# Reordering the tail of the software-pipelined schedule: attention output, first norm, last FFN blocks and next-batch V projections

A Trainium2 kernel in raw Bass, reviewed for correctness before it was run.

## The reference

~~~python
import numpy as np
import jax
import jax.numpy as jnp
def _softmax(x, axis=-1):
    return jax.nn.softmax(x, axis=axis)
def _gelu(x):
    return jax.nn.gelu(x, approximate=True)
def _silu(x):
    return jax.nn.silu(x)
def _sigmoid(x):
    return jax.nn.sigmoid(x)
def _layernorm(x, axis=-1, eps=1e-05):
    m = jnp.mean(x, axis=axis, keepdims=True)
    v = jnp.var(x, axis=axis, keepdims=True)
    return (x - m) / jnp.sqrt(v + eps)
def _scatter_add(tgt, idx, src, axis=0):
    return tgt.at[idx].add(src)
def _segment_sum(src, seg, n):
    return jax.ops.segment_sum(src, seg, n)
kernel_name = 'mk_decoder_postln_d1_seqx_r4_fd9e85'
def setup_inputs(seed: int=0):
    np.random.seed(seed)
    _w = jnp.asarray
    def _rec_inputs():
        import jax
        import jax.numpy as jnp
        _rk = jax.random.key(seed)
        x = 7.22e-05 + 1 * jax.random.normal(jax.random.fold_in(_rk, 1), (32, 256, 256), jnp.float32)
        _lenS = 256 - jax.random.randint(jax.random.fold_in(_rk, 7), (32,), 0, max(1, 256 // 4) + 1, jnp.int32)
        _lenS2 = 77 - jax.random.randint(jax.random.fold_in(_rk, 8), (32,), 0, max(1, 77 // 4) + 1, jnp.int32)
        _ctx_1024P = jax.random.normal(jax.random.fold_in(_rk, 11), (32, 16, 256), jnp.float32)
        _ctx_1024c = jax.random.dirichlet(jax.random.fold_in(_rk, 511), 0.3 * jnp.ones((16,), jnp.float32), (32, 77))
        _ctx_1024t = jnp.einsum('bsk,bkd->bsd', _ctx_1024c, _ctx_1024P)
        _ctx_1024t = _ctx_1024t * jax.lax.rsqrt(jnp.mean(jnp.square(_ctx_1024t)) + 1e-12) * 0.953939
        ctx_1024 = -1.81876e-05 + 0.999925 * (_ctx_1024t + 0.3 * jax.random.normal(jax.random.fold_in(_rk, 611), (32, 77, 256), jnp.float32))
        _validS = jnp.arange(256)[None, :] < _lenS[:, None]
        _validS2 = jnp.arange(77)[None, :] < _lenS2[:, None]
        _causal = jnp.tril(jnp.ones((256, 256), dtype=bool))
        mask_BxS2xS_ik0 = jnp.where(jnp.broadcast_to(_validS[:, None, :], (32, 77, 256)), 0, 1).astype(jnp.int32)
        return (x, ctx_1024, mask_BxS2xS_ik0)
    x, ctx_1024, mask_BxS2xS_ik0 = _rec_inputs()
    def _L0_attn_setup():
        import jax, jax.numpy as jnp
        import numpy as np
        D_MODEL = 256
        N_HEADS = 16
        D_HEAD = 64
        GROUP_SIZE = 2
        N_GROUPS = N_HEADS // GROUP_SIZE
        key = jax.random.key(seed)
        k1, k2, k3, k4, k5 = jax.random.split(key, 5)
        def xavier(k, shape):
            fan_in, fan_out = (shape[0], int(np.prod(shape[1:])))
            bound = float(np.sqrt(6.0 / (fan_in + fan_out)))
            return jax.random.uniform(k, shape, jnp.float32, -bound, bound)
        return {'resid': jax.random.normal(k1, (2, 512, D_MODEL), jnp.float32), 'W_Q': xavier(k2, (D_MODEL, N_HEADS, D_HEAD)), 'W_K': xavier(k3, (D_MODEL, N_GROUPS, D_HEAD)), 'W_V': xavier(k4, (D_MODEL, N_GROUPS, D_HEAD)), 'W_out': xavier(k5, (D_HEAD, N_HEADS, D_MODEL)), 'b_out': jnp.zeros((D_MODEL,), jnp.float32)}
    _L0_attn_all = _L0_attn_setup()
    _L0_attn_in = {k: v for k, v in _L0_attn_all.items() if k in ('W_Q', 'W_K', 'W_V', 'W_out', 'b_out')}
    del _L0_attn_all
    def _L0_xattn_setup():
        import jax, jax.numpy as jnp
        import numpy as np
        B, T, V, C = (32, 64, 250, 256)
        H, DH = (8, 64)
        INNER = H * DH
        K = 5
        SCALE = DH ** (-0.5)
        def layer_norm(x, w, b, eps=1e-05):
            mu = jnp.mean(x, axis=-1, keepdims=True)
            var = jnp.mean(jnp.square(x - mu), axis=-1, keepdims=True)
            return (x - mu) * jax.lax.rsqrt(var + eps) * w + b
        key = jax.random.key(seed)
        ks = jax.random.split(key, 8)
        x = jax.random.normal(ks[0], (B, T, C), dtype=jnp.float32)
        vision = jax.random.normal(ks[1], (B, V, C), dtype=jnp.float32)
        idx = jax.random.randint(ks[2], (B, T, K), 0, V)
        mask = jnp.zeros((B, V, T), jnp.int32)
        mask = mask.at[jnp.arange(B)[:, None, None], idx, jnp.arange(T)[None, :, None]].set(1)
        Wq = jax.random.normal(ks[3], (C, INNER), dtype=jnp.float32) * 0.02
        Wkv = jax.random.normal(ks[4], (C, 2 * INNER), dtype=jnp.float32) * 0.02
        Wout = jax.random.normal(ks[5], (INNER, C), dtype=jnp.float32) * 0.02
        return {'x': x, 'vision': vision, 'ln_w': jnp.ones((C,), jnp.float32), 'ln_b': jnp.zeros((C,), jnp.float32), 'Wq': Wq, 'Wkv': Wkv, 'Wout': Wout, 'attention_mask': mask, 'num_support': K}
    _L0_xattn_all = _L0_xattn_setup()
    _L0_xattn_in = {k: v for k, v in _L0_xattn_all.items() if k in ('ln_w', 'ln_b', 'Wq', 'Wkv', 'Wout')}
    del _L0_xattn_all
    def _L0_ffn_setup():
        import jax, jax.numpy as jnp
        import numpy as np
        DIM = 256
        HIDDEN = 768
        SCALE = 1.0 / 127.0
        def _dequant(w_int, dtype):
            return w_int.astype(dtype) * jnp.asarray(SCALE, dtype)
        key = jax.random.key(seed)
        k_x, k_g, k_u, k_d = jax.random.split(key, 4)
        x = jax.random.normal(k_x, (4, 512, DIM), dtype=jnp.float32)
        w_gate = jax.random.randint(k_g, (HIDDEN, DIM), -127, 128, dtype=jnp.int32)
        w_up = jax.random.randint(k_u, (HIDDEN, DIM), -127, 128, dtype=jnp.int32)
        w_down = jax.random.randint(k_d, (DIM, HIDDEN), -127, 128, dtype=jnp.int32)
        return {'x': x, 'w_gate': w_gate, 'w_up': w_up, 'w_down': w_down}
    _L0_ffn_all = _L0_ffn_setup()
    _L0_ffn_in = {k: v for k, v in _L0_ffn_all.items() if k in ('w_gate', 'w_up', 'w_down')}
    del _L0_ffn_all
    return {'x': x, 'ctx_1024': ctx_1024, 'mask_BxS2xS_ik0': mask_BxS2xS_ik0, 'L0_attn_W_Q': _L0_attn_in['W_Q'], 'L0_attn_W_K': _L0_attn_in['W_K'], 'L0_attn_W_V': _L0_attn_in['W_V'], 'L0_attn_W_out': _L0_attn_in['W_out'], 'L0_attn_b_out': _L0_attn_in['b_out'], 'L0_xattn_ln_w': _L0_xattn_in['ln_w'], 'L0_xattn_ln_b': _L0_xattn_in['ln_b'], 'L0_xattn_Wq': _L0_xattn_in['Wq'], 'L0_xattn_Wkv': _L0_xattn_in['Wkv'], 'L0_xattn_Wout': _L0_xattn_in['Wout'], 'L0_ffn_w_gate': _L0_ffn_in['w_gate'], 'L0_ffn_w_up': _L0_ffn_in['w_up'], 'L0_ffn_w_down': _L0_ffn_in['w_down']}
def reference(x, ctx_1024, mask_BxS2xS_ik0, L0_attn_W_Q, L0_attn_W_K, L0_attn_W_V, L0_attn_W_out, L0_attn_b_out, L0_xattn_ln_w, L0_xattn_ln_b, L0_xattn_Wq, L0_xattn_Wkv, L0_xattn_Wout, L0_ffn_w_gate, L0_ffn_w_up, L0_ffn_w_down):
    import jax
    import jax.numpy as jnp
    def _L0_attn_ref(resid, W_Q, W_K, W_V, W_out, b_out):
        import jax, jax.numpy as jnp
        import numpy as np
        D_MODEL = 256
        N_HEADS = 16
        D_HEAD = 64
        GROUP_SIZE = 2
        N_GROUPS = N_HEADS // GROUP_SIZE
        batch, seq, _ = resid.shape
        q = jnp.einsum('bsd,dhe->bshe', resid, W_Q)
        q = q.reshape(batch, seq, N_GROUPS, GROUP_SIZE, D_HEAD)
        k = jnp.einsum('bsd,dge->bsge', resid, W_K)
        v = jnp.einsum('bsd,dge->bsge', resid, W_V)
        scores = jnp.einsum('bqgre,bkge->bgrqk', q, k) / jnp.sqrt(jnp.float32(D_HEAD))
        causal_mask = jnp.triu(jnp.ones((seq, seq), bool), k=1)
        scores = jnp.where(causal_mask, jnp.float32(-1000000.0), scores)
        probs = jax.nn.softmax(scores, axis=-1)
        z = jnp.einsum('bgrqk,bkge->bqgre', probs, v)
        z = z.reshape(batch, seq, N_HEADS, D_HEAD)
        out = jnp.einsum('bshe,ehd->bsd', z, W_out) + b_out
        return out
    def _L0_xattn_ref(x, vision, ln_w, ln_b, Wq, Wkv, Wout, attention_mask, num_support):
        import jax, jax.numpy as jnp
        import numpy as np
        B, T, V, C = (32, 64, 250, 256)
        H, DH = (8, 64)
        INNER = H * DH
        K = 5
        SCALE = DH ** (-0.5)
        def layer_norm(x, w, b, eps=1e-05):
            mu = jnp.mean(x, axis=-1, keepdims=True)
            var = jnp.mean(jnp.square(x - mu), axis=-1, keepdims=True)
            return (x - mu) * jax.lax.rsqrt(var + eps) * w + b
        Bb, Tt, Cc = x.shape
        Vv = vision.shape[1]
        am_t = jnp.transpose(attention_mask, (0, 2, 1))
        idxs = jnp.where(am_t != 0, jnp.arange(Vv, dtype=jnp.int32), Vv)
        padded = -jax.lax.top_k(-idxs, num_support)[0]
        vision_pad = jnp.concatenate([vision, jnp.zeros((Bb, 1, Cc), vision.dtype)], axis=1)
        vg = vision_pad[jnp.arange(Bb)[:, None, None], padded]
        valid = padded != Vv
        xn = layer_norm(x, ln_w, ln_b)
        q = jnp.einsum('btc,ce->bte', xn, Wq) * SCALE
        kv = jnp.einsum('btkc,ce->btke', vg, Wkv)
        k, v = jnp.split(kv, 2, axis=-1)
        qh = q.reshape(Bb, Tt, H, DH)
        kh = k.reshape(Bb, Tt, num_support, H, DH)
        vh = v.reshape(Bb, Tt, num_support, H, DH)
        sim = jnp.einsum('bthd,btkhd->bthk', qh, kh)
        sim = sim + jnp.where(valid, 0.0, -10000.0)[:, :, None, :]
        attn = jax.nn.softmax(sim, axis=-1)
        attn = attn * valid[:, :, None, :].astype(attn.dtype)
        out = jnp.einsum('bthk,btkhd->bthd', attn, vh).reshape(Bb, Tt, INNER)
        return jnp.einsum('bte,ec->btc', out, Wout)
    def _L0_ffn_ref(x, w_gate, w_up, w_down):
        import jax, jax.numpy as jnp
        import numpy as np
        DIM = 256
        HIDDEN = 768
        SCALE = 1.0 / 127.0
        def _dequant(w_int, dtype):
            return w_int.astype(dtype) * jnp.asarray(SCALE, dtype)
        wg = _dequant(w_gate, x.dtype)
        wu = _dequant(w_up, x.dtype)
        wd = _dequant(w_down, x.dtype)
        gate = jnp.einsum('bsd,hd->bsh', x, wg)
        up = jnp.einsum('bsd,hd->bsh', x, wu)
        h = jax.nn.silu(gate) * up
        return jnp.einsum('bsh,dh->bsd', h, wd)
    x = _layernorm(x + _L0_attn_ref(x, L0_attn_W_Q, L0_attn_W_K, L0_attn_W_V, L0_attn_W_out, L0_attn_b_out), axis=-1)
    x = _layernorm(x + _L0_xattn_ref(x, ctx_1024, L0_xattn_ln_w, L0_xattn_ln_b, L0_xattn_Wq, L0_xattn_Wkv, L0_xattn_Wout, mask_BxS2xS_ik0, 5), axis=-1)
    x = _layernorm(x + _L0_ffn_ref(x, L0_ffn_w_gate, L0_ffn_w_up, L0_ffn_w_down), axis=-1)
    return x
_drawn_inputs = setup_inputs
def setup_inputs(seed=0):
    import zlib
    import numpy as np
    out = dict(_drawn_inputs(seed))
    spreads = {'L0_attn_b_out': (0.0, 0.1), 'L0_xattn_ln_w': (1.0, 0.6), 'L0_xattn_ln_b': (0.0, 2.0)}
    factors = {'L0_xattn_Wq': 8.0}
    for name, (base, spread) in spreads.items():
        noise = np.random.default_rng([zlib.crc32(name.encode()), seed]).standard_normal(out[name].shape)
        drawn = base * np.exp(spread * noise) if base else spread * noise
        out[name] = jnp.asarray(drawn.astype(out[name].dtype))
    for name, factor in factors.items():
        out[name] = (out[name] * factor).astype(out[name].dtype)
    return out
~~~

## The kernel before

This version passed the check below.

Parts that the change does not touch are left out, as marked.

~~~python
from contextlib import ExitStack
import concourse.bass as bass
from concourse import mybir
F32 = mybir.dt.float32
F32R = mybir.dt.float32r
I32 = mybir.dt.int32
ALU = mybir.AluOpType
ACT = mybir.ActivationFunctionType
AX_X = mybir.AxisListType.X
P = 128
EPS = 1e-5
NEG = -1e30
PAD_BIAS = -10000.0
TOP = 5
QUANT = 1.0 / 127.0
class Signal:
    def __init__(self, nc, ctx, name, per_batch, unit=1):
        self.sem = ctx.enter_context(nc.semaphore(name))
        self.per_batch = per_batch
        self.unit = unit
    def at(self, batch, count):
        value = (batch * self.per_batch + count) * self.unit
        return max(value, 0) if isinstance(value, int) else value
class Chain:
    def __init__(self, nc, ctx, name, per_batch):
        self.sem = ctx.enter_context(nc.semaphore(name))
        self.per_batch = per_batch
        self.n = 0
    def begin(self):
        self.n = 0
    def next(self):
        self.n += 1
        return self.sem
    def so_far(self, batch):
        return batch * self.per_batch + self.n
    def end(self):
        assert self.n == self.per_batch, (self.n, self.per_batch)
T_LAG, P_LAG = 2, 3
SEQUENCE = [
    ["S", "rXK", "rT10", "rT11"],
    ["S", "aQ2", "rXV"],
    ["T", "S", "rXQ0", "rXQ1"],
    ["T", "S", "rSIM00", "rSIM01", "P", "aQ3"],
    ["T", "S", "rSIM10", "rSIM11", "P"],
    ["T", "S", "rT200", "rT201", "P"],
    ["T", "S", "rXPV0", "rT210", "rT211", "P"],
    ["T", "S", "rXPV1", "P", "nQ0"],
    ["T", "nK0", "rXOUT", "P", "nQ1"],
    ["T", "nK1", "rT30", "rT31", "P", "rFFN0", "rFFN1"],
    ["P", "rFFN2", "rFFN3", "nV0", "rDOWN0", "rFFN4", "rFFN5", "aOUT", "nV1", "rDOWN1"],
]
BANKS = 3
class Phase:
    def __init__(self, b, parts, turn):
        self.b, self.rb, self.turn = b, b - 1, turn
        self.attn, self.rest, self.next = "a" in parts, "r" in parts, "n" in parts
        names = [n for step in SEQUENCE for n in step if n[0] in parts]
        assert len(names) % BANKS == 0
        self.turns = len(names) // BANKS
        self.index = {n: i for i, n in enumerate(names)}
    def step(self, i):
        pair = {"S": i, "T": i - T_LAG, "P": i - P_LAG}
        return [(n, pair.get(n)) for n in SEQUENCE[i] if n in self.index or (n in pair and self.attn)]
    def bank(self, name):
        return self.index[name] % BANKS
    def full(self, name):
        return self.turn * BANKS + self.index[name] + 1
    def read(self, *names, before=None):
        counts = {}
        for name in names + (before,) * (before is not None):
            turns = self.index[name] // BANKS + (name != before)
            counts[self.bank(name)] = max(turns, counts.get(self.bank(name), 0))
        return [(bank, self.turn + turns) for bank, turns in counts.items()]
def decoder_layer(nc, x, xT, ctxT, maskT, wq, wk, wv, wo, b_out, ln_w, ln_b, xwq, xwkv, xwo, wg, wu, wd, out):
    B, S, D = x.shape
    V = ctxT.shape[2]
    KD = D // P
    T = S // P
    HE = wq.shape[1]
    KE = wk.shape[1]
    E = 64
    NP = HE // P
    NJ = KE // P
    XE = xwq.shape[1]
    XP = XE // P
    XH = XE // E
    HID = wg.shape[1]
    KH = HID // P
    SCALE = E ** -0.5
    NORMS = 4
    PAIR = T * S + T * P
    def phases(eng, body):
        start = Phase(-1, "n", 0)
        first = Phase(0, "an", start.turns)
        full = Phase(1, "arn", start.turns + first.turns)
        last = Phase(B - 1, "ar", full.turn + (B - 2) * full.turns)
        end = Phase(B, "r", last.turn + last.turns)
        body(start)
        body(first)
        with eng.Fori(1, B - 1) as b:
            body(Phase(b, "arn", b * full.turns + (full.turn - full.turns)))
        body(last)
        body(end)
    with ExitStack() as ctx:
        def sb(name, shape, dt=F32):
            return ctx.enter_context(nc.sbuf_tensor(name, shape, dt))
        def signal(name, per_batch, unit=1):
            return Signal(nc, ctx, name, per_batch, unit)
        def halves(name, shape):
            return sb(name + "_hi", shape, F32R), sb(name + "_lo", shape, F32R)
        wq_s = halves("wq", [P, KD, HE])
        wk_s = halves("wk", [P, KD, KE])
        wv_s = halves("wv", [P, KD, KE])
        wo_s = halves("wo", [P, NP, D])
        xwq_s = halves("xwq", [P, KD, XE])
        xwk = sb("xwk", [P, KD, XE])
        xwv_s = halves("xwv", [P, KD, XE])
        xwo_s = halves("xwo", [P, XP, D])
        wg_s = halves("wg", [P, KD, HID])
        wu_s = halves("wu", [P, KD, HID])
        wd_s = halves("wd", [P, KH, D])
        lnw = sb("lnw", [P, KD])
        lnb = sb("lnb", [P, KD])
        bias = sb("bias", [P, D])
        ident = sb("ident", [P, P])
        causal = sb("causal", [P, S])
        ones = sb("ones", [P, V])
        minus_half = sb("minus_half", [P, T])
        eps = sb("eps", [P, T])
        x_in = sb("x_in", [P, T, D])
        xT_in = sb("xT_in", [P, KD, S])
        xT_s = halves("xTs", [P, KD, S])
        QT = sb("QT", [P, 2, 2, S])
        KB = sb("KB", [P, NJ, 2, S])
        Vt = sb("Vt", [P, T, KE])
        SM = sb("SM", [P, 2, PAIR])
        least = sb("least", [P, 2, 4])
        total = sb("total", [P, 2, 4])
        PT = sb("PT", [P, 2, PAIR])
        Z_s = halves("Z", [P, NP, S])
        X = sb("X", [P, T, D])
        XN = sb("XN", [P, T * D])
        XN_t = XN[:, :].rearrange("p (t d) -> p t d", t=T)
        Y = sb("Y", [P, T, D])
        NT_s = halves("NT", [P, KD, S])
        stats = sb("stats", [P, NORMS, T, 6])
        moments = sb("moments", [P, NORMS, T, 2])
        var = sb("var", [P, NORMS, T])
        rstd = sb("rstd", [P, NORMS, T])
        ctx_in = sb("ctx_in", [P, KD, P])
        ctx_s = halves("ctxs", [P, KD, P])
        mask_in = sb("mask_in", [P, T, V], I32)
        allowed = sb("allowed", [P, T, V])
        taken = sb("taken", [P, T, V])
        count = sb("count", [P, T, 2])
        pad_bias = sb("pad_bias", [P, T])
        KX = sb("KX", [P, XP, 2 * V])
        VX = sb("VX", [P, XE])
        SX = sb("SX", [P, XH, V])
        PX = sb("PX", [P, XH, P])
        pmax = sb("pmax", [P, 3, XH])
        den = sb("den", [P, 2, XH])
        QX = sb("QX", [P, XH * P])
        QX_q = QX[:, :].rearrange("p (c s) -> p c s", c=XP)
        QX_p = QX[:, :].rearrange("p (h s) -> p h s", h=XH)
        G = sb("G", [P, 2, S])
        H_s = halves("H", [P, KH // 2, S])
        ZX_s = [z[:, NP - XP:NP, :] for z in Z_s]
        stage = [PX[:, :, :].rearrange("p h s -> p (h s)"), QX[:, :]]
        def bank(name):
            return ctx.enter_context(nc.psum_tensor(name, [P, 512], F32))
        gen = [bank(f"gen{i}") for i in range(BANKS)]
        s_ps = [bank(f"s_ps{i}") for i in range(2)]
        pt_ps = [bank(f"pt_ps{i}") for i in range(2)]
        z_ps = bank("z_ps")
        staged = [signal(f"staged{i}", 0, 16) for i in range(2)]
        w_high = signal("w_high", 0)
        w_low = signal("w_low", 0)
        small_in = signal("small_in", 0, 16)
        pool_set = signal("pool_set", 0)
        xT_loaded = signal("xT_loaded", 1, 16)
        x_loaded = signal("x_loaded", 1, 16)
        ctx_loaded = signal("ctx_loaded", 1, 16)
        mask_loaded = signal("mask_loaded", 1, 16)
        y_free = signal("y_free", 1, 16)
        gen_full = ctx.enter_context(nc.semaphore("gen_full"))
        gen_read = [ctx.enter_context(nc.semaphore(f"gen_read{i}")) for i in range(BANKS)]
        xT_high = signal("xT_high", 1)
        xT_low = signal("xT_low", 1)
        x_biased = signal("x_biased", 1)
        s_full = signal("s_full", 2 * NP)
        s_masked = signal("s_masked", 2 * NP)
        exp_done = signal("exp_done", NP)
        p_ready = signal("p_ready", NP)
        pt_full = signal("pt_full", 2 * NP)
# ... lines 196 to 200 left out
        xn_ready = signal("xn_ready", 1)
        moments_a = signal("moments_a", 2)
        rstd_a = signal("rstd_a", 2)
        dve_a = Chain(nc, ctx, "dve_a", NP + 3)
        pool_a = Chain(nc, ctx, "pool_a", 2)
        moments_r = signal("moments_r", 2)
        rstd_r = signal("rstd_r", 2)
# ... lines 208 to 216 left out
        x2_ready = signal("x2_ready", 1)
        tanh_done = signal("tanh_done", KH)
        h_high = signal("h_high", KH)
        h_low = signal("h_low", KH)
        out_ready = signal("out_ready", 1)
        waited = ctx.enter_context(nc.semaphore("waited"))
# ... lines 223 to 234 left out
        EARLY = 4
# ... lines 236 to 238 left out
        SETS = 10
# ... lines 240 to 243 left out
        def _(sp):
# ... lines 245 to 248 left out
            def load_x(b):
                sp.wait_ge(moments_a.sem, moments_a.at(b, -1))
                sp.dma_start(x_in[:, :, :], x[b].rearrange("(t p) d -> p t d", p=P)).then_inc(x_loaded.sem, 16)
            def load_ctx(b):
                if not isinstance(b, int) or b > 0:
                    sp.wait_ge(s_full.sem, s_full.at(b, 5))
                sp.dma_start(ctx_in[:, :, 0:V], ctxT[b].rearrange("(k p) v -> p k v", p=P)).then_inc(ctx_loaded.sem, 16)
# ... lines 256 to 286 left out
        def _(pe):
# ... lines 288 to 297 left out
            def body(ph):
# ... lines 299 to 311 left out
                def fill(name):
# ... lines 313 to 374 left out
                    elif kind[:4] == "DOWN":
                        half = KH // 2
                        pe.wait_ge(h_low.sem, h_low.at(rb, half * (c + 1)))
                        for t in range(T):
# ... lines 379 to 405 left out
                def values(i):
# ... lines 407 to 418 left out
                    ins.then_inc(z_full.sem, 1)
                if ph.attn and not ph.rest:
                    for bank in range(BANKS):
                        pe.wait_ge(gen_read[bank], ph.turn)
                for i in range(len(SEQUENCE)):
                    for name, pair in ph.step(i):
# ... lines 425 to 430 left out
                        else:
                            if name == "nQ0":
                                pe.wait_ge(xT_high.sem, xT_high.at(b + 1, 1))
                                pe.wait_ge(xT_low.sem, xT_low.at(b + 1, 1))
                            if not ph.attn and ph.next:
                                pe.wait_ge(w_low.sem, {"Q": 2, "K": 3, "V": 4}[name[1]])
                            if not ph.rest and name == "aOUT":
                                pe.wait_ge(w_low.sem, len(weights))
                                pe.wait_ge(small_in.sem, 16 * 4)
# ... lines 440 to 444 left out
        def _(act):
# ... lines 446 to 450 left out
            def body(ph):
                b, rb = ph.b, ph.rb
                def gated_high(m):
                    for bank, value in ph.read(f"rFFN{m}"):
                        act.wait_ge(gen_read[bank], value)
                    if m == KH // 2:
                        act.wait_ge(gen_full, ph.full("rDOWN0"))
                    copy(H_s[0][:, m % (KH // 2), :], G[:, m % 2, :]).then_inc(h_high.sem, 1)
                def fill(name):
                    ps = gen[ph.bank(name)]
                    read_out = gen_read[ph.bank(name)]
                    kind, c = name[1:], int(name[-1]) if name[-1].isdigit() else 0
                    if kind[:4] == "DOWN":
                        gated_high(KH // 2 * (c + 1) - 1)
                    if kind[0] == "V" or kind in ("OUT", "XV", "XOUT") or kind[:3] == "SIM" or kind[:4] == "DOWN":
                        return
# ... lines 467 to 498 left out
                    elif kind[:3] == "FFN":
                        if c >= 2:
                            act.wait_ge(h_low.sem, h_low.at(rb, c - 1))
                        act.activation(G[:, c % 2, :], ps[:, 0:S], ACT.Tanh, scale=0.5 * QUANT)\
                            .then_inc(tanh_done.sem, 1)
                        if c % (KH // 2) > 0:
                            gated_high(c - 1)
                def exps(i):
# ... lines 507 to 517 left out
                def split_x():
                    act.wait_ge(xT_loaded.sem, xT_loaded.at(b + 1, 1))
                    copy(xT_s[0][:, :, :], xT_in[:, :, :]).then_inc(xT_high.sem, 1)
                if ph.next and not ph.attn:
                    split_x()
                if ph.rest:
                    act.wait_ge(ctx_loaded.sem, ctx_loaded.at(rb, 1))
                    copy(ctx_s[0][:, :, :], ctx_in[:, :, :]).then_inc(ctx_high.sem, 1)
                for i in range(len(SEQUENCE)):
                    for name, pair in ph.step(i):
# ... lines 528 to 537 left out
                        else:
                            fill(name)
                            if name in ("rSIM01", "rSIM11"):
                                context_exps(int(name[4]))
                    if ph.next and ph.attn and i == 5:
                        split_x()
                    if ph.attn and not ph.rest:
                        for n in late_weights[i]:
                            split_weight(n)
# ... lines 547 to 552 left out
        def _(dve):
# ... lines 554 to 559 left out
            def body(ph):
# ... lines 561 to 587 left out
                    dve.tensor_scalar(count[:, :, 0], found, -1.0, float(TOP), ALU.mult, ALU.add)
                    dve.tensor_scalar(count[:, :, 1], found, float(TOP), NEG, ALU.is_ge, ALU.mult).then_inc(dve_r.next(), 1)
                    dve.wait_ge(dve_r.sem, dve_r.so_far(rb))
                    dve.tensor_scalar(count[:, :, 0], count[:, :, 0], 0.0, None, ALU.max)
                    dve.tensor_scalar(pad_bias[:, :], count[:, :, 1], PAD_BIAS, None, ALU.add)
                    dve.scalar_tensor_tensor(out=taken[:, :, :], in0=taken[:, :, :], scalar=float(TOP),
                                                        in1=allowed[:, :, :], op0=ALU.is_le, op1=ALU.mult).then_inc(dve_r.next(), 1)
                    dve.wait_ge(dve_r.sem, dve_r.so_far(rb))
                    dve.tensor_scalar(taken[:, :, :], taken[:, :, :], -1.0, -NEG, ALU.add, ALU.mult)\
                        .then_inc(mask_read.sem, 1)
                def context_shift(t):
                    for bank, value in ph.read(f"rSIM{t}0", f"rSIM{t}1"):
                        dve.wait_ge(gen_read[bank], value)
                    dve.tensor_reduce(pmax[:, 0, :], SX[:, :, :], AX_X, ALU.max).then_inc(dve_r.next(), 1)
                    dve.wait_ge(dve_r.sem, dve_r.so_far(rb))
                    dve.tensor_scalar(pmax[:, 0, :], pmax[:, 0, :], pad_bias[:, t:t + 1], None, ALU.max).then_inc(dve_r.next(), 1)
                    dve.wait_ge(dve_r.sem, dve_r.so_far(rb))
                    dve.tensor_scalar(pmax[:, 1, :], pmax[:, 0, :], -1.0, pad_bias[:, t:t + 1], ALU.mult, ALU.add)
                    dve.tensor_tensor(SX[:, :, :], SX[:, :, :], pmax[:, 0, :].unsqueeze(2).broadcast_to([P, XH, V]),
                                      ALU.subtract).then_inc(sx_shifted.sem, 1)
                def context_probs(t):
                    dve.wait_ge(sx_exp.sem, sx_exp.at(rb, t + 1))
                    dve.tensor_reduce(den[:, 0, :], SX[:, :, :], AX_X, ALU.add).then_inc(dve_r.next(), 1)
                    dve.wait_ge(dve_r.sem, dve_r.so_far(rb))
                    dve.scalar_tensor_tensor(out=den[:, 1, :], in0=pmax[:, 2, :], scalar=count[:, t, 0:1],
                                                        in1=den[:, 0, :], op0=ALU.mult, op1=ALU.add).then_inc(dve_r.next(), 1)
                    dve.wait_ge(dve_r.sem, dve_r.so_far(rb))
                    dve.reciprocal(den[:, 0, :], den[:, 1, :]).then_inc(dve_r.next(), 1)
                    dve.wait_ge(dve_r.sem, dve_r.so_far(rb))
                    if t > 0:
                        dve.wait_ge(gen_full, ph.full(f"rT2{t - 1}1"))
                    dve.tensor_tensor(PX[:, :, 0:V], SX[:, :, :], den[:, 0, :].unsqueeze(2).broadcast_to([P, XH, V]),
                                      ALU.mult).then_inc(px_ready.sem, 1)
                def fill(name):
                    ps = gen[ph.bank(name)]
                    two = halves_view(ps[:, :])
                    read_out = gen_read[ph.bank(name)]
                    kind, c = name[1:], int(name[-1]) if name[-1].isdigit() else 0
                    if kind[0] == "V":
                        dve.wait_ge(gen_full, ph.full(name))
                        dve.tensor_copy(Vt[:, c, :], ps[:, :]).then_inc(read_out, 1)
                    elif kind == "OUT":
                        dve.wait_ge(x_biased.sem, x_biased.at(b, 1))
                        dve.wait_ge(gen_full, ph.full(name))
                        dve.tensor_tensor(X[:, :, :], two, x_in[:, :, :], ALU.add).then_inc(read_out, 1)
                    elif kind == "T11":
                        dve.wait_ge(nt_high.sem, nt_high.at(rb, 1))
                        dve.tensor_tensor(NT_s[1][:, :, :], halves_view(XN[:, :]), NT_s[0][:, :, :].bitcast(F32),
                                          ALU.subtract).then_inc(nt_low.sem, 1)
                    elif kind == "XV":
                        dve.wait_ge(gen_full, ph.full(name))
                        dve.tensor_copy(VX[:, :], ps[:, :]).then_inc(read_out, 1)
                    elif kind[:3] == "SIM":
                        t = int(kind[3])
                        if name == "rSIM00":
                            dve.wait_ge(mask_read.sem, mask_read.at(rb, 1))
                        if t > 0:
                            dve.wait_ge(px_ready.sem, px_ready.at(rb, t))
                        dve.wait_ge(gen_full, ph.full(name))
                        dve.scalar_tensor_tensor(out=SX[:, 4 * c:4 * c + 4, :],
                                                 in0=ps[:, 0:4 * V].rearrange("p (h v) -> p h v", h=4), scalar=SCALE,
                                                 in1=taken[:, t, :].unsqueeze(1).broadcast_to([P, 4, V]),
                                                 op0=ALU.mult, op1=ALU.add).then_inc(read_out, 1)
                    elif kind[:3] == "XPV":
                        dve.wait_ge(zx_high.sem, zx_high.at(rb, c + 1))
                        cols = slice(c * P, (c + 1) * P)
                        dve.tensor_tensor(ZX_s[1][:, :, cols], ps[:, :].rearrange("p (m s) -> p m s", m=XP),
                                          ZX_s[0][:, :, cols].bitcast(F32), ALU.subtract).then_inc(read_out, 1)
                    elif kind == "XOUT":
                        dve.wait_ge(gen_full, ph.full(name))
                        dve.tensor_tensor(X[:, :, :], two, X[:, :, :], ALU.add).then_inc(read_out, 1)
                        for bank, value in ph.read(name):
                            dve.wait_ge(gen_read[bank], value)
                        moments_of(X, 2, dve_r, rb, moments_r)
                        dve.wait_ge(rstd_r.sem, rstd_r.at(rb, 1))
                        normed(X, X, 2).then_inc(x2_ready.sem, 1)
                    elif kind[:2] == "T3":
                        dve.wait_ge(nt_high.sem, nt_high.at(rb, 2 + c))
                        dve.tensor_tensor(NT_s[1][:, c, :], ps[:, 0:S], NT_s[0][:, c, :].bitcast(F32),
                                          ALU.subtract).then_inc(read_out, 1)
                    elif kind[:3] == "FFN":
                        dve.wait_ge(tanh_done.sem, tanh_done.at(rb, c + 1))
                        g = G[:, c % 2, :]
                        dve.scalar_tensor_tensor(out=g, in0=g, scalar=1.0, in1=ps[:, 0:S],
                                                            op0=ALU.add, op1=ALU.mult).then_inc(dve_r.next(), 1)
                        dve.wait_ge(dve_r.sem, dve_r.so_far(rb))
                        dve.tensor_tensor(g, ps[:, S:2 * S], g, ALU.mult).then_inc(read_out, 1)
                    elif kind == "DOWN0":
                        dve.wait_ge(y_free.sem, y_free.at(rb, 1))
                        dve.wait_ge(gen_full, ph.full(name))
                        dve.scalar_tensor_tensor(out=Y[:, :, :], in0=two, scalar=0.5 * QUANT ** 3, in1=X[:, :, :],
                                                 op0=ALU.mult, op1=ALU.add).then_inc(read_out, 1)
                    elif kind == "DOWN1":
                        dve.wait_ge(gen_full, ph.full(name))
                        dve.scalar_tensor_tensor(out=Y[:, :, :], in0=two, scalar=0.5 * QUANT ** 3, in1=Y[:, :, :],
                                                 op0=ALU.mult, op1=ALU.add).then_inc(read_out, 1)
                def masked(i):
                    dve.wait_ge(pt_full.sem, pt_full.at(b, 2 * i - 2))
                    for t in range(T):
                        keys = P * (t + 1)
                        dve.wait_ge(s_full.sem, s_full.at(b, 2 * i + t + 1))
                        stand_alone()
                        for h in range(2):
                            at = 2 * P * t + h * keys
                            ins = dve.tensor_tensor_reduce(SM[:, i % 2, at:at + keys],
                                                           s_ps[t][:, h * keys:(h + 1) * keys],
                                                           causal[:, S - keys:S], -SCALE, -3 * NEG, ALU.add, ALU.min,
                                                           least[:, i % 2, 2 * t + h:2 * t + h + 1])
                        ins.then_inc(s_masked.sem, 1)
                def first_normed():
                    dve.wait_ge(rstd_a.sem, rstd_a.at(b, 1))
                    normed(X, X, 0).then_inc(dve_a.next(), 1)
                    dve.wait_ge(dve_a.sem, dve_a.so_far(b))
                    moments_of(X, 1, dve_a, b, moments_a)
                def normalised(i):
                    dve.wait_ge(exp_done.sem, exp_done.at(b, i + 1))
                    dve.reciprocal(total[:, i % 2, :], total[:, i % 2, :]).then_inc(dve_a.next(), 1)
                    dve.wait_ge(dve_a.sem, dve_a.so_far(b))
                    for n, (at, keys) in enumerate(((0, P), (P, P), (2 * P, S), (2 * P + S, S))):
                        part = SM[:, i % 2, at:at + keys]
                        ins = dve.tensor_scalar(part, part, total[:, i % 2, n:n + 1], None, ALU.mult)
                    ins.then_inc(p_ready.sem, 1)
                for i in range(len(SEQUENCE)):
                    if ph.attn and 1 <= i <= NP:
                        normalised(i - 1)
                    for name, pair in ph.step(i):
                        if name == "T":
                            dve.wait_ge(pt_full.sem, pt_full.at(b, 2 * pair + 2))
                            dve.wait_ge(z_full.sem, z_full.at(b, pair - 1))
                            dve.tensor_copy(PT[:, pair % 2, 2 * S:PAIR], pt_ps[1][:, 0:2 * P])\
                                .then_inc(pt1_ready.sem, 1)
                        elif name == "S":
                            masked(pair)
                        elif name == "P":
                            if pair % 2:
                                dve.wait_ge(z_high.sem, z_high.at(b, (pair + 1) // 2))
                                dve.tensor_tensor(Z_s[1][:, pair - 1:pair + 1, :], halves_view(z_ps[:, :]),
                                                  Z_s[0][:, pair - 1:pair + 1, :].bitcast(F32),
                                                  ALU.subtract).then_inc(z_low.sem, 1)
                        else:
                            if name == "rT10":
                                dve.wait_ge(rstd_a.sem, rstd_a.at(rb, 2))
                                normed(XN_t, X, 1).then_inc(xn_ready.sem, 1)
                            if name == "rSIM10":
                                context_probs(0)
                            if name == "rDOWN1" and ph.attn:
                                first_normed()
                            fill(name)
                            if name in ("rSIM01", "rSIM11"):
                                context_shift(int(name[4]))
                            if name == "aOUT":
                                for bank, value in ph.read(name):
                                    dve.wait_ge(gen_read[bank], value)
                                moments_of(X, 0, dve_a, b, moments_a)
                    if ph.rest and i == 2:
                        masks()
                    if ph.rest and i == 5:
                        context_probs(1)
                    if ph.attn and not ph.rest:
                        for n in late_weights[i]:
                            split_weight(n)
                if ph.attn and not ph.rest:
                    first_normed()
                if ph.attn:
                    dve_a.end()
                if ph.rest:
                    for bank, value in ph.read("rDOWN1"):
                        dve.wait_ge(gen_read[bank], value)
                    moments_of(Y, 3, dve_r, rb, moments_r)
                if ph.rest:
                    dve.wait_ge(rstd_r.sem, rstd_r.at(rb, 2))
                    normed(Y, Y, 3).then_inc(out_ready.sem, 1)
                    dve_r.end()
                if ph.attn and not ph.rest:
                    dve.wait_ge(pool_set.sem, SETS + 1)
            for n in range(EARLY):
                split_weight(n)
            dve.wait_ge(pool_set.sem, pool_set.at(0, SETS))
            phases(dve, body)
        @block.gpsimd
        def _(pool):
            def body(ph):
                b, rb = ph.b, ph.rb
                pool_a.begin()
                pool_r.begin()
                def inverse_deviation(k, chain, batch, moments_ready, rstd_ready, count):
                    pool.wait_ge(moments_ready.sem, moments_ready.at(batch, count))
                    pool.tensor_tensor(var[:, k, :], moments[:, k, :, 1], eps[:, :], ALU.add)\
                        .then_inc(chain.next(), 1)
                    pool.wait_ge(chain.sem, chain.so_far(batch))
                    pool.tensor_tensor(rstd[:, k, :], var[:, k, :], minus_half[:, :], ALU.pow)\
                        .then_inc(rstd_ready.sem, 1)
                if ph.rest:
                    pool.wait_ge(ctx_high.sem, ctx_high.at(rb, 1))
                    pool.tensor_tensor(ctx_s[1][:, :, :], ctx_in[:, :, :], ctx_s[0][:, :, :].bitcast(F32),
                                       ALU.subtract).then_inc(ctx_low.sem, 1)
                if ph.next:
                    pool.wait_ge(xT_high.sem, xT_high.at(b + 1, 1))
                    pool.tensor_tensor(xT_s[1][:, :, :], xT_in[:, :, :], xT_s[0][:, :, :].bitcast(F32),
                                       ALU.subtract).then_inc(xT_low.sem, 1)
                if ph.attn:
                    pool.wait_ge(x_loaded.sem, x_loaded.at(b, 1))
                    pool.tensor_tensor(x_in[:, :, :], x_in[:, :, :], bias[:, :].unsqueeze(1).broadcast_to([P, T, D]),
                                       ALU.add).then_inc(x_biased.sem, 1)
                if ph.attn and not ph.rest:
                    pool.wait_ge(w_low.sem, len(weights))
                    pool.memset(PX[:, :, :], 0.0).then_inc(pool_set.sem, 1)
                if ph.rest:
                    inverse_deviation(2, pool_r, rb, moments_r, rstd_r, 1)
                    for m in range(KH):
                        pool.wait_ge(h_high.sem, h_high.at(rb, m + 1))
                        slot = m % (KH // 2)
                        pool.tensor_tensor(H_s[1][:, slot, :], G[:, m % 2, :], H_s[0][:, slot, :].bitcast(F32),
                                           ALU.subtract).then_inc(h_low.sem, 1)
                if ph.attn:
                    inverse_deviation(0, pool_a, b, moments_a, rstd_a, 1)
                    inverse_deviation(1, pool_a, b, moments_a, rstd_a, 2)
                if ph.rest:
                    inverse_deviation(3, pool_r, rb, moments_r, rstd_r, 2)
            pool.memset(Y[:, :, :], 0.0).then_inc(y_free.sem, 16)
            zeros = [ident, ctx_in, KB, causal, KX]
            for z in zeros:
                pool.memset(z[tuple([slice(None)] * len(z.shape))], 0.0).then_inc(pool_set.sem, 1)
            pool.memset(ones[:, :], 1.0).then_inc(pool_set.sem, 1)
            pool.memset(minus_half[:, :], -0.5).then_inc(pool_set.sem, 1)
            pool.memset(eps[:, :], EPS).then_inc(pool_set.sem, 1)
            pool.wait_ge(pool_set.sem, pool_set.at(0, 8))
            pool.affine_select(out=ident[:, :], in_=ident[:, :], compare_op=ALU.not_equal, fill=1.0, base=0,
                               pattern=[[-1, P]], channel_multiplier=1).then_inc(pool_set.sem, 1)
            pool.affine_select(out=causal[:, P:S], in_=causal[:, P:S], compare_op=ALU.is_ge, fill=NEG, base=0,
                               pattern=[[-1, P]], channel_multiplier=1).then_inc(pool_set.sem, 1)
            pool.wait_ge(small_in.sem, small_in.at(0, 4))
            phases(pool, body)
_ORDER = ["x", "xT", "ctxT", "maskT", "wq", "wk", "wv", "wo", "b_out", "ln_w", "ln_b", "xwq", "xwkv", "xwo",
          "wg", "wu", "wd"]
def kernel(x, ctx_1024, mask_BxS2xS_ik0, L0_attn_W_Q, L0_attn_W_K, L0_attn_W_V, L0_attn_W_out, L0_attn_b_out,
           L0_xattn_ln_w, L0_xattn_ln_b, L0_xattn_Wq, L0_xattn_Wkv, L0_xattn_Wout, L0_ffn_w_gate, L0_ffn_w_up,
           L0_ffn_w_down):
    import numpy as np
    import concourse.bacc as bacc
    from concourse.bass_utils import run_bass_kernel_spmd
    def lay(a, *axes):
        return np.ascontiguousarray(np.transpose(np.asarray(a), axes))
    D, NH, E = L0_attn_W_Q.shape
    pairs = (NH // 4, 2, 2)
    wq = lay(np.asarray(L0_attn_W_Q).reshape(D, *pairs, E), 0, 1, 3, 2, 4).reshape(D, NH * E)
    wo = lay(np.asarray(L0_attn_W_out).reshape(E, *pairs, D), 1, 3, 2, 0, 4).reshape(NH * E, D)
    arrays = {
        "x": lay(x, 0, 1, 2), "xT": lay(x, 0, 2, 1), "ctxT": lay(ctx_1024, 0, 2, 1),
        "maskT": lay(mask_BxS2xS_ik0, 0, 2, 1),
        "wq": wq, "wk": lay(L0_attn_W_K, 0, 1, 2).reshape(D, -1), "wv": lay(L0_attn_W_V, 0, 1, 2).reshape(D, -1),
        "wo": wo, "b_out": lay(L0_attn_b_out, 0), "ln_w": lay(np.asarray(L0_xattn_ln_w).reshape(-1, P), 1, 0),
        "ln_b": lay(np.asarray(L0_xattn_ln_b).reshape(-1, P), 1, 0),
        "xwq": lay(L0_xattn_Wq, 0, 1), "xwkv": lay(L0_xattn_Wkv, 0, 1), "xwo": lay(L0_xattn_Wout, 0, 1),
        "wg": lay(L0_ffn_w_gate, 1, 0), "wu": lay(L0_ffn_w_up, 1, 0), "wd": lay(L0_ffn_w_down, 1, 0),
    }
    nc = bacc.Bacc("TRN2", target_bir_lowering=False, num_devices=1)
    inputs = {f"in_{n}": arrays[n] for n in _ORDER}
    args = [nc.dram_tensor(n, a.shape, mybir.dt.from_np(a.dtype), kind="ExternalInput").ap()
            for n, a in inputs.items()]
    out = nc.dram_tensor("out", x.shape, F32, kind="ExternalOutput").ap()
    decoder_layer(nc, *args, out)
    r = run_bass_kernel_spmd(nc, [inputs], core_ids=[0])
    return r.results[0]["out"]
~~~

## The change

The change moves the attention output projection `aOUT` to just after `rDOWN0`, and the V projection `nV0` of the next batch to just before `nV1`. The vector engine then takes the first layer norm before `rFFN5`, and GpSimd computes the two inverse deviations inside its FFN loop, before blocks 4 and 5. The norm chain that the next batch's cross-attention waits for thus runs under the last FFN blocks instead of after them.

~~~diff
--- before.py
+++ after.py
@@ -46,9 +46,9 @@
     ["T", "S", "rXPV0", "rT210", "rT211", "P"],
     ["T", "S", "rXPV1", "P", "nQ0"],
     ["T", "nK0", "rXOUT", "P", "nQ1"],
     ["T", "nK1", "rT30", "rT31", "P", "rFFN0", "rFFN1"],
-    ["P", "rFFN2", "rFFN3", "nV0", "rDOWN0", "rFFN4", "rFFN5", "aOUT", "nV1", "rDOWN1"],
+    ["P", "rFFN2", "rFFN3", "rDOWN0", "aOUT", "rFFN4", "rFFN5", "nV0", "nV1", "rDOWN1"],
 ]
 BANKS = 3
 class Phase:
     def __init__(self, b, parts, turn):
@@ -729,9 +729,9 @@
                                 dve.wait_ge(rstd_a.sem, rstd_a.at(rb, 2))
                                 normed(XN_t, X, 1).then_inc(xn_ready.sem, 1)
                             if name == "rSIM10":
                                 context_probs(0)
-                            if name == "rDOWN1" and ph.attn:
+                            if name == "rFFN5" and ph.attn:
                                 first_normed()
                             fill(name)
                             if name in ("rSIM01", "rSIM11"):
                                 context_shift(int(name[4]))
@@ -794,13 +794,17 @@
                     pool.memset(PX[:, :, :], 0.0).then_inc(pool_set.sem, 1)
                 if ph.rest:
                     inverse_deviation(2, pool_r, rb, moments_r, rstd_r, 1)
                     for m in range(KH):
+                        if ph.attn and m == KH - 2:
+                            inverse_deviation(0, pool_a, b, moments_a, rstd_a, 1)
+                        if ph.attn and m == KH - 1:
+                            inverse_deviation(1, pool_a, b, moments_a, rstd_a, 2)
                         pool.wait_ge(h_high.sem, h_high.at(rb, m + 1))
                         slot = m % (KH // 2)
                         pool.tensor_tensor(H_s[1][:, slot, :], G[:, m % 2, :], H_s[0][:, slot, :].bitcast(F32),
                                            ALU.subtract).then_inc(h_low.sem, 1)
-                if ph.attn:
+                if ph.attn and not ph.rest:
                     inverse_deviation(0, pool_a, b, moments_a, rstd_a, 1)
                     inverse_deviation(1, pool_a, b, moments_a, rstd_a, 2)
                 if ph.rest:
                     inverse_deviation(3, pool_r, rb, moments_r, rstd_r, 2)
~~~

## The check

The check is the build for the chip, then a run in the instruction-level simulator with its race detector on. The run must end, and the outputs must be finite and agree with the reference within bounds. The ways it can end:

A. it passes
B. a data race: two accesses to the same memory (SBUF, PSUM or DRAM) that nothing orders, a PSUM bank conflict among them
C. a semaphore race: a wait that different increments can meet, or an increment or clear that is not ordered with a wait and can change what the wait sees
D. deadlock or hang: instructions wait on each other for ever, whether the build finds the cycle, the simulator stops, or the run times out
E. NaN or inf turns up in an output or on the way
F. wrong values: finite, but they differ from the reference by more than the check allows
G. a read of memory that was never written or still holds another tile's data, or an access out of bounds
H. the build refuses the kernel: no space, an operand or instruction that the hardware rules do not allow, or a check of the builder such as low-precision accumulation
I. the chip stops the program with an error

## The review, before the run

**Bank numbering.** A name's bank is its index modulo 3.
- `arn` keeps 36 names and 12 turns. Its tail is FFN2 27/b0, FFN3 28/b1, DOWN0 29/b2, aOUT 30/b0, FFN4 31/b1, FFN5 32/b2, nV0 33/b0, nV1 34/b1, DOWN1 35/b2.
- `ar` keeps 30 names: DOWN0 25/b1, aOUT 26/b2, FFN4 27/b0, FFN5 28/b1, DOWN1 29/b2.
- `an` keeps 9 names, with aOUT, nV0, nV1 at 6, 7, 8.
- `n` and `r` do not change.

The assertion holds. `full` and `read` derive from the index, so every engine sees the same numbers.

**Deadlock, full phase.**
- DOWN0 needs `h_low` 3. ACT issues `gated_high(2)` at its own DOWN0 slot, after tanh3 and DVE's FFN2, so it is reachable.
- aOUT needs FFN2 read (b0). FFN4 needs FFN3 read (b1). FFN5 needs DOWN0 read (b2). All three reads come earlier in DVE order.
- Pool finishes m=3 after `gated_high(3)`, which needs FFN3 read and DOWN0 full. It then waits for `moments_a` 1, which DVE signals at aOUT, before FFN4.
- `first_normed` needs `rstd_a` 1, which Pool gives before m=4.
- Pool m=4 needs `gated_high(4)`. That follows tanh5, which needs `h_low` 4 (m=0..3), and DVE's FFN4, which precedes `first_normed`.
- Pool then waits for `moments_a` 2, given by `first_normed` before DVE's FFN5. m=5 needs FFN5 read.

No cycle appears, and the `ar` order resolves the same way.

**First phase.** PE now waits for all of `w_low` before nV0 as well as aOUT. DVE already blocked on aOUT before any step-10 weight split in the passing version, so all splits must come earlier. None visible depends on nV0.

**Counts.** `inverse_deviation` 0 and 1 run once per attention phase: in the loop when `ph.rest`, after it otherwise. `first_normed` runs once: before `rFFN5`, or after the steps in `an`. `pool_a` stays at 2, and the `dve_a` count does not change.

**`Vt`.** nV0 still follows `P` of pair 7 on PE, so `gen_full` covers the old reads. The next phase's `rXK` and `rT10` wait for banks 0 and 1 (`rT10` and `rT11` for banks 1 and 2 after `an`), before its first `P` in step 3.

**`H_s`, `G`.** Slot reuse at m=3 still waits for `ph.full("rDOWN0")`. The tanh still waits for `h_low`.

**`x_in`.** `load_x` waits for `moments_a`, signalled after aOUT has been read. It only happens earlier.

**`Y`.** DOWN0's write reaches DOWN1's read with several DVE self-waits between them, among them the `gen_read` wait after aOUT and the `dve_a` waits.

**`X`, the place that deserves least trust.** DOWN0 reads the old residual, `in1=X[:, :, :]`. aOUT now follows directly with `dve.tensor_tensor(X[:, :, :], two, x_in[:, :, :], ALU.add)`. The waits between are `x_biased` and `gen_full` for aOUT, and PE's aOUT needs only FFN2's bank read. No semaphore orders DOWN0's completion before this write.

Formerly the `dve_r` waits of FFN4 and FFN5 lay between. What remains is write-after-read in DVE program order. The Trainium skill's VectorE page documents the same-engine hazard as read-after-write; a later streaming instruction should not write ahead of the earlier one's reads, so values are right.

A strict detector might still object. The kernel itself guards a similar case: `px_ready` before SIM10 overwrites `SX`. That shows caution but does not prove a requirement. PE's T30/T31 reads of `X` are covered by `gen_full`.

**Other `X` hazards.** `moments_of(X, 0, ...)` follows the `gen_read` wait. `normed` follows `rstd_a`. The second moments follow `dve_a`.

**Numerics and build.** The same arithmetic, shapes and memory are used. There is no new uninitialised read.

Chances: A 0.58, B 0.27, C 0.03, D 0.07, E 0.01, F 0.02, G 0.01, H 0.005, I 0.005.

Forecast: A

## The result

The version failed with a data race.

~~~text
RaceCondition: Single-core race (core 0)
WRITE(X) without proper synchronization with prior op READ(X) which is DVE instruction #315, but this WRITE is only synchronized with DVE instructions through #313.
Prior Instruction I-3349 : DVE TensorScalarPtr wait:S[gen_full]>=R[DVE_tmp_3346] out=[dt.float32@Y_set:[[512, 128], [1, 512]]] in=[dt.float32@gen2_set:[[512, 128], [1, 512]], 0.00000024409497637892914, dt.float32@X_set:[[512, 128], [1, 512]]] op0=AluOpType.mult reverse0=False op1=AluOpType.add reverse1=False apply_transpose=False is_tensor_scalar_addr=False is_scalar_tensor_tensor=True is_tensor_tensor_scan=False negate_second_output=False  update:S[gen_read2]++1
Current Instruction I-3356 : DVE TensorTensor wait:S[gen_full]>=R[DVE_tmp_3353] out=[dt.float32@X_set:[[512, 128], [1, 512]]] in=[dt.float32@gen0_set:[[512, 128], [1, 512]], dt.float32@x_in_set:[[512, 128], [1, 512]]] op=AluOpType.add  update:S[gen_read0]++1
~~~

## The repair

A later version passed the same check. Against the failing version:

~~~diff
--- before.py
+++ after.py
@@ -622,18 +622,21 @@
                     ps = gen[ph.bank(name)]
                     two = halves_view(ps[:, :])
                     read_out = gen_read[ph.bank(name)]
                     kind, c = name[1:], int(name[-1]) if name[-1].isdigit() else 0
                     if kind[0] == "V":
                         dve.wait_ge(gen_full, ph.full(name))
                         dve.tensor_copy(Vt[:, c, :], ps[:, :]).then_inc(read_out, 1)
                     elif kind == "OUT":
                         dve.wait_ge(x_biased.sem, x_biased.at(b, 1))
+                        if ph.rest:
+                            for bank, value in ph.read("rDOWN0"):
+                                dve.wait_ge(gen_read[bank], value)
                         dve.wait_ge(gen_full, ph.full(name))
                         dve.tensor_tensor(X[:, :, :], two, x_in[:, :, :], ALU.add).then_inc(read_out, 1)
                     elif kind == "T11":
                         dve.wait_ge(nt_high.sem, nt_high.at(rb, 1))
                         dve.tensor_tensor(NT_s[1][:, :, :], halves_view(XN[:, :]), NT_s[0][:, :, :].bitcast(F32),
                                           ALU.subtract).then_inc(nt_low.sem, 1)
                     elif kind == "XV":
                         dve.wait_ge(gen_full, ph.full(name))
                         dve.tensor_copy(VX[:, :], ps[:, :]).then_inc(read_out, 1)
~~~

## Why

**The fault.** The new last row of `SEQUENCE` places `aOUT` directly after `rDOWN0`. On the vector engine that puts two accesses to `X` next to each other.
- `DOWN0` reads the old residual: `scalar=0.5 * QUANT ** 3, in1=X[:, :, :]`, followed by `.then_inc(read_out, 1)`.
- `aOUT` overwrites it: `dve.tensor_tensor(X[:, :, :], two, x_in[:, :, :], ALU.add)`.

The tool's pair is exactly this one. The prior instruction multiplies by 0.000000244, which is 0.5/127³, writes `Y`, reads `X` and increments `gen_read2`. The current instruction adds a bank and `x_in` into `X` and increments `gen_read0`. The banks name the phase: in `arn`, `DOWN0` is index 29 (bank 2) and `aOUT` is index 30 (bank 0), while in `ar` they would be banks 1 and 2. So this is the loop's phase; the message gives no trip.

**What orders the two.** Before the write, DVE waits for `x_biased`, which Pool signals after reading `x_in`, and for `gen_full` at `aOUT`. By the bank numbers, PE's fill of bank 0 depends on the read of `FFN2` at index 27, not on `DOWN0`. The lines of PE's fill are left out.

The last self-wait on DVE is the `dve_r` wait inside `FFN3`, after its first instruction. If only DVE's data instructions are counted, that instruction is #313, the second `FFN3` product is #314 and `DOWN0` is #315. This agrees with "only synchronized with DVE instructions through #313". The count is an inference, since the listing of instructions is not shown.

**Why the earlier order passed.** `rFFN4` and `rFFN5` stood between the two. Each contains `dve.wait_ge(dve_r.sem, dve_r.so_far(rb))` on an instruction later than `DOWN0`, so its completion was covered. By the indices, `aOUT` (33) also reused the bank of `DOWN0` (30), so the bank's turn gave a second path through PE and `gen_full`. The reorder removed both.

**The repair.** The added lines are
`for bank, value in ph.read("rDOWN0"):` and `dve.wait_ge(gen_read[bank], value)`.

In `arn`, `read` gives bank 2 and `self.turn + 29 // 3 + 1`, that is 10 reads of bank 2 in this phase. The tenth (indices 2, 5, …, 29) is the increment carried by `DOWN0` itself. The next use of bank 2 is `rFFN5` at index 32, which comes later on DVE, so no other increment can meet the wait early. The write to `X` now starts only after `DOWN0` has completed.

That is a real completion wait on the reading instruction, so it removes the missing order rather than hiding it from the detector. The guard `if ph.rest:` is needed because phase `an` has no `rDOWN0` in its index. The same lines cover `ar`.

**What has nothing to do with it.** The repair leaves the rest of the change as it was: `first_normed` before `rFFN5`, the two `inverse_deviation` calls inside Pool's loop, and `nV0` and `nV1` before `rDOWN1`. The repaired version passed with all of them.

**Not settled.** The failing run stopped at this pair, so it shows no output values. Whether restoring only the position of `aOUT` would also pass was not run.

## On a chip

Nothing shown proves harm on a chip: the PSUM page describes VectorE's queue as strict first-in first-out, and by the code both instructions walk `X` in the same order, so the later write should trail the earlier read. The VectorE page measures stale data between unwaited instructions for read-after-write only; write-after-read of this shape is not measured there, so the order is unguarded rather than known safe.

## The review in hindsight

The review named the right lines, the right hazard and the right cause: "No semaphore orders DOWN0's completion before this write." It also saw that the `dve_r` waits of `FFN4` and `FFN5` had lain between, and that PE's `aOUT` needs only `FFN2`'s read. It gave B 0.27 and still chose A.

"What remains is write-after-read in DVE program order" was correct; the step that went wrong is the weight given to the argument after it, that "values are right". That answers whether a chip would compute wrongly. The check runs with the race detector on. The review wrote "A strict detector might still object", yet it forecast a pass with nothing to show that program order on one engine would satisfy the detector.

The code held better evidence than it was given. `dve.wait_ge(px_ready.sem, px_ready.at(rb, t))` guards a pure write-after-read on DVE, the reuse of `SX` after the `PX` product. The review cited this and dismissed it: "That shows caution but does not prove a requirement." Another write of `X` has such an order too: `first_normed` rewrites `X` only after `rstd_a`, which follows the moments' reads. Between `DOWN0` and `aOUT` the visible code had no such wait.

The remaining findings on deadlock and counts agree with the repaired run, which kept that order and passed.

## What to carry to other kernels

When steps of a raw-semaphore schedule are reordered, list every buffer overwritten in place and find the wait that proves the last reader complete, even when reader and writer are on the same engine. Program order on VectorE did not satisfy the race detector for a write after a read. The order may have come by accident from self-waits of steps in between, or from sharing a bank. If the steps move away, add an explicit wait on the increment that the reading instruction itself carries, and check that no other increment can meet that wait early and that it closes no cycle.
